# A change to a kernel

A Trainium2 kernel in raw Bass. Each change is traced through the code before it is run; then its result is given, and at the end why.

## The inputs

From the reference program:

~~~python
kernel_name = 'mk_gnn_ffn_d1_gnn_r8_b8a4d5'
~~~

The reference program's inputs, by name, type and shape:

~~~text
x: float32 [1250, 768]
src: int32 [41250]
dst: int32 [41250]
L0_gnn_W1: float32 [768, 768]
L0_gnn_att_src1: float32 [768]
L0_gnn_att_dst1: float32 [768]
L0_gnn_b1: float32 [768]
L0_gnn_W2: float32 [768, 768]
L0_gnn_att_src2: float32 [768]
L0_gnn_att_dst2: float32 [768]
L0_gnn_b2: float32 [768]
L0_ffn_Wqkv: float32 [768, 2304]
L0_ffn_Wproj: float32 [768, 768]
L0_ffn_Wrouter: float32 [768, 8]
L0_ffn_W1: float32 [8, 768, 384]
L0_ffn_W2: float32 [8, 384, 768]
L0_ffn_ln1_g: float32 [768]
L0_ffn_ln1_b: float32 [768]
L0_ffn_ln2_g: float32 [768]
L0_ffn_ln2_b: float32 [768]
~~~

## The kernel

This version passes the check below. Parts that the changes do not touch are left out, as marked.

~~~python
import math
import numpy as np
import concourse.bass as bass
from concourse import mybir
from contextlib import ExitStack
N = 1250
P = 125
T = N // P
D = 768
KD = D // 128
HALF = D // 2
EDGES = 41250
H = 12
HD = D // H
NE = 8
FF = 384
# ... lines 17 to 21 left out
GQ = 250
# ... lines 23 to 26 left out
BANK = 512
S = 128
TILES = (2 * N + NE * (S - 1)) // S
ROW = D + NE
# ... lines 31 to 104 left out
        self.eng, self.sem, self.base, self.turn, self.n = eng, sem, 0, 0, 0
    def did(self, ins):
        ins.then_inc(self.sem, 1)
        self.n += 1
    def wait(self):
        self.eng.wait_ge(self.sem, self.turn + (self.base + self.n))
    def loop(self, i, per):
        self.base, self.n, self.turn, self.per = self.base + self.n, 0, i * per, per
    def end(self, turns):
        assert self.n == self.per, (self.n, self.per)
        self.base, self.n, self.turn = self.base + turns * self.per, 0, 0
def build(nc, x, src, dst, gw1, gas1, gad1, gb1, gw2, gas2, gad2, gb2,
# ... lines 117 to 130 left out
    def put(name, shape, dt, at=None):
        n = int(np.prod(shape[1:])) * size[dt]
        n = (n + 31) // 32 * 32
        if at is None:
            at = top[0]
            top[0] += n
        put.end = at + n
        assert base + put.end <= nc.sbuf_usable_end, (name, put.end)
        return nc.alloc_sbuf_tensor_at(name, shape, dt, offset=base + at)
    ident = put("ident", [128, 128], f32)
# ... lines 141 to 148 left out
    MROW = top[0]
# ... lines 150 to 152 left out
    mrow = put("mrow", [T, P], f32r, at=MROW)
    assert put.end <= top[0]
    mcol = put("mcol", [P, 2, T], f32)
# ... lines 156 to 226 left out
    digit = put("digit", [128, 3, NCOLS], f32, at=put.end)
# ... lines 228 to 237 stand in the diff
    XT = FREE
    xthi = put("xthi", [128, KD, N], f32r, at=XT)
    xtlo = put("xtlo", [128, KD, N], f32r, at=put.end)
    VAT = put.end
    val = put("val", [P, H // 2, T, 128], f32, at=VAT)
# ... lines 243 to 245 left out
    q2 = put("q2", [128, 2, N], f32r, at=put.end)
# ... lines 247 to 251 left out
    wqst = put("wqst", [128, 2, KD, 128], f32, at=put.end)
# ... lines 253 to 262 stand in the diff
    oxlo = put("oxlo", [128, 2, D - 18], f32r, at=put.end)
# ... lines 264 to 266 left out
    wrst = put("wrst", [128, KD, NE], f32, at=put.end)
# ... lines 268 to 273 stand in the diff
    ythi = put("ythi", [128, KD, P], f32r, at=put.end)
    ytlo = put("ytlo", [128, KD, P], f32r, at=put.end)
    RINGS_END = put.end
    xg = put("xg", [S, 2, ROW], f32, at=RINGS)
# ... lines 278 to 292 left out
    both = put("both", [P, T, NE], f32, at=put.end)
# ... lines 294 to 310 left out
    index = put("index", [S, 2, TILES], i32, at=put.end)
    later = put("later", [S, 2, TILES], f32, at=put.end)
# ... lines 313 to 320 stand in the diff
    eslot = put("eslot", [S, TILES], i32, at=put.end)
    reach = put("reach", [S, TILES, NE + 1], f32, at=put.end)
    w1hi = put("w1hi", [128, 2, KD, FF], f32r, at=XT)
    w1lo = put("w1lo", [128, 2, KD, FF], f32r, at=put.end)
# ... lines 325 to 339 left out
    with ctx:
        ps = ctx.enter_context(nc.psum_tensor("ps", [128, 8 * BANK], f32))
        sems = {}
        def sem(name):
            if name not in sems:
                sems[name] = ctx.enter_context(nc.semaphore(name))
            return sems[name]
        def bank(b, rows=128, cols=BANK):
            return ps[0:rows, b * BANK:b * BANK + cols]
# ... lines 349 to 367 left out
        def alone(eng):
            eng.sem_inc(sem("passed"), 1)
# ... lines 370 to 379 left out
        def load_split_sp(sp, n, dram, stage, chunks):
            for k in chunks:
                if k >= 2:
                    sp.wait_ge(sem("w_lo"), KD * n + k - 1)
                sp.dma_start(stage[:, k % 2, :], dram[k * 128:(k + 1) * 128, :]).then_inc(sem(f"w_in{k % 2}"), 16)
        def split_act(act, n, stage, hi, chunks=range(KD)):
            for k in chunks:
                act.wait_ge(sem(f"w_in{k % 2}"), 16 * (KD // 2 * n + k // 2 + 1))
                act.activation(hi[:, k, :], stage[:, k % 2, :], ACT.Copy).then_inc(sem("w_hi"), 1)
        def split_pool(pool, n, stage, hi, lo, chunks=range(KD)):
            for k in chunks:
                pool.wait_ge(sem("w_hi"), KD * n + k + 1)
# ... lines 392 to 408 left out
            last.then_inc(sem("tile_raw"), 1)
# ... lines 410 to 415 left out
                pe.wait_ge(sem("tile_yfree"), T + t + 1)
# ... lines 417 to 422 left out
            last.then_inc(sem("tile_y"), 1)
# ... lines 424 to 439 left out
            act.wait_ge(sem("tile_raw"), T + t + 3)
            act.wait_ge(sem("tile_y"), T + t + 1)
            act.activation(halves(txhi2[:, t % 2, :]), two(0, 128, 3 * P), ACT.Relu).then_inc(sem("tile_hi"), 1)
        def result2(act, t):
            act.wait_ge(sem("tile_y"), T + t + 3)
# ... lines 445 to 491 left out
                .then_inc(sem("tile_yfree"), 1)
# ... lines 493 to 515 left out
        def product_score2(dve, k):
            if k == 0:
                dve.wait_ge(sem("att_in"), 64)
            dve.wait_ge(sem("w_hi"), KD + k + 1)
# ... lines 520 to 565 left out
        def v_turn(pe, t):
# ... lines 567 to 574 left out
            last.then_inc(sem("tile_raw"), 1)
        def v_half(pe, t, h):
            u = t % 2
            if t == h == 0:
                pe.wait_ge(sem("w_lo"), 3 * KD)
            if h == 0:
                pe.wait_ge(sem("tile_lo"), 2 * T + t + 3)
                if t < 2:
                    pe.wait_ge(sem("agg_read"), 2 * T + t + 1)
                else:
# ... lines 585 to 591 stand in the diff
            act.wait_ge(sem("tile_raw"), 2 * T + t + 3)
            act.activation(xthi[:, :, t * P:(t + 1) * P].rearrange("p (a k) c -> p a k c", a=2),
                           two(t % 2 * 2, 128, 3 * P).rearrange("p a (k c) -> p a k c", k=3), ACT.Copy).then_inc(sem("tile_hi"), 1)
        def v_out(act, t):
            act.wait_ge(sem("tile_y"), 2 * T + t + 3)
            act.activation(val[:, :, t, :].rearrange("p (a r) c -> p a r c", a=2),
                           two(4 + 2 * (t % 2), P, HALF).rearrange("p a (r c) -> p a r c", c=128), ACT.Copy)\
                .then_inc(sem("tile_yfree"), 1)
        def v_lower(dve, t):
            dve.wait_ge(sem("tile_hi"), 2 * T + t + 1)
            dve.tensor_tensor(xtlo[:, :, t * P:(t + 1) * P].rearrange("p (a k) c -> p a k c", a=2),
                              two(t % 2 * 2, 128, 3 * P).rearrange("p a (k c) -> p a k c", k=3),
                              xthi[:, :, t * P:(t + 1) * P].rearrange("p (a k) c -> p a k c", a=2).bitcast(f32),
                              ALU.subtract).then_inc(sem("tile_lo"), 1)
# ... lines 606 to 624 left out
        def source_row1(act, n):
# ... lines 626 to 628 left out
            act.activation(srow[0:k, 0:rows], ps[0:k, SPARE:SPARE + rows], ACT.Copy).then_inc(sem("agg_esb"), 1)
# ... lines 630 to 639 left out
        def product_score1(dve, k):
            if k == 0:
                dve.wait_ge(sem("att_in"), 32)
            dve.wait_ge(sem("w_hi"), k + 1)
# ... lines 644 to 683 left out
            pe.wait_ge(sem("tile_yfree"), T * (n + 1) + 1)
            sums(0, 0, range(T - 1))
            pe.wait_ge(sem("tile_yfree"), T * (n + 1) + 2)
# ... lines 687 to 734 left out
        def leaky(dve, n, t):
            dve.wait_ge(sem("agg_raw"), t + (T * n + 1))
            if n == 0 and t == 1:
                dve.wait_ge(sem("tile_y"), T + 2)
# ... lines 739 to 759 left out
        def agg_dve(dve, order, n, before, finish, after):
            def maximum(t):
                far_max(dve, order, n, t)
                shift_sum(dve, order, n, t)
                shift(dve, order, n, t)
            def step(k):
# ... lines 766 to 783 left out
            maximum(2)
            for k in range(T + 3):
                step(k)
            dve.wait_ge(sem("agg_w"), T * (n + 1))
# ... lines 788 to 793 stand in the diff
        NUM_AT = ((8, 13, 18, 22), (9, 13, 18, 22))
# ... lines 795 to 800 stand in the diff
        def by_pool(j):
# ... lines 802 to 808 left out
        def attention_pe(pe):
            pe.sem_inc(sem("pv"), PV0)
            def project(p, between=None, ahead=None):
                pe.wait_ge(sem("wq_lo"), p + 2)
                if not isinstance(p, int):
                    pe.wait_ge(sem("m_set"), 3 * p)
                for m in range(2):
                    for c, (at, n) in enumerate(CHUNKS):
                        if m:
# ... lines 818 to 826 left out
            def rough(p, e, t):
                if t == 0:
                    pe.wait_ge(sem("q_lo"), 2 * p + e + 1)
# ... lines 830 to 858 stand in the diff
                    o = ps[0:P, (3 + b) * BANK + z * GQ:(3 + b) * BANK + (z + 1) * GQ]
                    pe.matmul(o, kst[:, e, kt * P:(kt + 1) * P], qst[:, e, g * GQ:(g + 1) * GQ],
                              start=True, stop=False)
                    last = pe.matmul(o, k2[:, e, kt * P:(kt + 1) * P], q2[:, e, g * GQ:(g + 1) * GQ],
                                     start=False, stop=True)
                last.then_inc(sem("st"), 1)
            def weighted(p, e, j):
# ... lines 866 to 868 left out
                if kp == 0:
                    pe.wait_ge(sem("o_row"), 2 * NG * p + (NG * e + g + 1))
                    if not (isinstance(p, int) and p == H // 2 - 1 and NG * e + g >= NG + 2):
# ... lines 872 to 887 stand in the diff
                for j in range(LAG):
                    scores(p, e, j)
# ... lines 890 to 897 stand in the diff
                    scores(p, e, j)
                    aside(j - 0.5)
                    weighted(p, e, j - LAG)
                    aside(j)
# ... lines 902 to 904 left out
            def pair(p, last):
                head(p, 0, (p, 1))
                if not last:
                    tail(p, 0, (UNITS - 3, UNITS - 2))
                    project(p + 1, lambda: tail(p, 0, (UNITS - 1,)), lambda: start(p, 1))
                    head(p, 1, (p + 1, 0))
                    start(p + 1, 0, lambda j: weighted(p, 1, UNITS - LAG + j))
                else:
                    start(p, 1, lambda j: weighted(p, 0, UNITS - LAG + j))
                    head(p, 1, None)
                    tail(p, 1)
            for i in range(T - 2):
                v_turn(pe, i + 1)
                v_half(pe, i // 2, i % 2)
            v_turn(pe, T - 1)
            v_half(pe, T // 2 - 1, 0)
            pe.wait_ge(sem("tile_lo"), 3 * T + 2)
            project(0)
# ... lines 923 to 936 stand in the diff
                act.wait_ge(sem("wq_in"), 32 * p + 32)
                if not isinstance(p, int) or p > 0:
                    act.wait_ge(sem("qk_raw"), 6 * p)
                act.activation(wqhi[:, :, :, :].rearrange("p m k c -> p (m k c)"),
                               wqst[:, :, :, :].rearrange("p m k c -> p (m k c)"), ACT.Copy).then_inc(sem("wq_hi"), 1)
            def set_raw(p, chunks=range(6)):
                if (not isinstance(p, int) or p > 0) and chunks[0] == 0:
                    act.wait_ge(sem("qk_split"), 2 * p)
                for j in chunks:
# ... lines 946 to 948 left out
                    act.activation(raw[:, m, at:at + n], bank(c, 128, n), ACT.Copy).then_inc(sem("raw_set"), 1)
            def set_k(p, e):
                r = 64 * e
                act.wait_ge(sem("raw_set"), 6 * p + 6)
                act.wait_ge(sem("q_hi"), 2 * p + e + 1)
                act.activation(kst[64 - r:128 - r, e, :], raw[r:r + 64, 1, :], ACT.Copy).then_inc(sem("kst_set"), 1)
            def set_q(p, e):
                r = 64 * e
                act.activation(q2[r:r + 64, e, :], qst[r:r + 64, e, :].bitcast(f32), ACT.Copy).then_inc(sem("q2_set"), 1)
            def set_m(p, e, i):
                r = 64 * (1 - e)
                act.wait_ge(sem("m_raw"), 3 * p + (2 * e + i + 1))
                if i == 0:
# ... lines 962 to 971 stand in the diff
                    act.wait_ge(sem("v_set"), 2 * p + 2)
                b = (6 + (NG * e + g) % 2) * BANK
                act.activation(outt[64 * e:64 * e + HD, ds(p, 1), g * GQ:(g + 1) * GQ].rearrange("c o q -> c (o q)"),
                               ps[0:HD, b:b + GQ], ACT.Copy).then_inc(sem("o_part"), 1)
            def exps(p, e, between):
                for j in range(UNITS):
# ... lines 978 to 980 left out
                    act.activation(prhi[:, n % RING, :], bank(3 + n % 3, P, 2 * GQ), ACT.Exp, scale=float(HD) ** -0.5)
                    wait_lo(act, p, e, j - place(e, j)[1])
                    act.activation(prob[:, n % 3, :], bank(3 + n % 3, P, 2 * GQ), ACT.Exp, scale=float(HD) ** -0.5)\
                        .then_inc(sem("exp"), 1)
# ... lines 985 to 994 stand in the diff
                else:
                    for k in range(KD):
                        (steps, more)[k // 3][5 * (k % 3) + 9] = lambda k=k: split_act(act, 3, wpst, wphi, (k,))
                for g, j in enumerate(NUM_AT[0]):
                    steps[j] = lambda g=g: numerators(p, 0, g)
                if not isinstance(p, int) or p > 0:
                    steps[4] = lambda: numerators(p - 1, 1, NG - 1)
                exps(p, 0, steps)
                if not last:
                    for g, j in enumerate(NUM_AT[1]):
                        more[j] = lambda g=g: numerators(p, 1, g)
                    set_raw(p + 1, (0,))
                    numerators(p, 0, NG - 1)
                    set_raw(p + 1, range(1, 5))
                else:
                    more[4] = lambda: numerators(p, 0, NG - 1)
                    for t in range(2):
                        more[O_HI_AT[t]] = lambda t=t: o_hi(act, t)
                exps(p, 1, more)
            act.sem_inc(sem("exp"), 3)
            act.sem_inc(sem("o_part"), 2)
            for t in range(T // 2 - 1):
# ... lines 1017 to 1019 left out
                v_out(act, t)
                if t == 2:
                    split_qk(0)
            set_raw(0)
# ... lines 1024 to 1034 stand in the diff
            pair(H // 2 - 1, True)
        def lower_part(eng, p, e, j, done):
# ... lines 1037 to 1046 left out
                last.then_inc(sem("wq_lo"), 1)
        def attention_dve(dve, order):
            dve.sem_inc(sem("o_row"), 2)
            dve.sem_inc(sem("pr_lo"), 3)
            dve.wait_ge(sem("set_pool"), HEADS_CLEAR)
            def split(p, e, step):
                r = 64 * e
                if step == 0:
                    dve.wait_ge(sem("raw_set"), 6 * p + 3)
                    if not isinstance(p, int) or p > 0:
                        dve.wait_ge(sem("st"), PAIR * p + (UNITS * e - UNITS))
                    dve.tensor_copy(qst[r:r + 64, e, :], raw[r:r + 64, 0, :]).then_inc(sem("q_hi"), 1)
                elif step == 1:
                    dve.wait_ge(sem("raw_set"), 6 * p + 6)
                    dve.tensor_copy(kst[r:r + 64, e, :], raw[r:r + 64, 1, :]).then_inc(sem("k_hi"), 1)
                elif step == 2:
                    dve.wait_ge(sem("q_hi"), 2 * p + e + 1)
                    dve.tensor_tensor(qst[64 - r:128 - r, e, :], raw[r:r + 64, 0, :], qst[r:r + 64, e, :].bitcast(f32),
                                      ALU.subtract).then_inc(sem("q_lo"), 1)
                else:
                    dve.wait_ge(sem("k_hi"), 2 * p + e + 1)
                    dve.tensor_tensor(k2[r:r + 64, e, :], raw[r:r + 64, 1, :], kst[r:r + 64, e, :].bitcast(f32),
                                      ALU.subtract).then_inc(sem("qk_split"), 1)
            def maximum(p, e, t):
                dve.wait_ge(sem("rough"), 20 * p + (10 * e + t + 1))
                dve.tensor_reduce(mcol[:, e, t:t + 1], ps[0:P, 0:N], AX.X, ALU.max, negate=True).then_inc(sem("max"), 1)
            def pv_done(p, e, g):
                dve.wait_ge(sem("pv"), PAIR * p + (UNITS * e + 5 * g + 5 + PV0))
                if e == g == 0:
                    dve.wait_ge(sem("v_set"), 2 * p + 2)
# ... lines 1077 to 1079 left out
            def outputs(p, e, g):
                b = pv_done(p, e, g)
                dve.tensor_copy(zt[64 * e:64 * e + HD, g * GQ:(g + 1) * GQ], ps[HD:2 * HD, b:b + GQ]).then_inc(sem("o_row"), 1)
            def last_outputs(p, g):
# ... lines 1084 to 1088 left out
                dve.tensor_tensor(heads(p, 1, g), ps[0:HD, b:b + GQ], z, ALU.mult).then_inc(sem("o_row"), 1)
# ... lines 1090 to 1093 left out
            def quotients(p, g, both):
                order.wait()
                dve.wait_ge(sem("o_part"), 2 * NG * p + (g + 3))
                dve.tensor_tensor(heads(p, 0, g), heads(p, 0, g), zt[0:HD, g * GQ:(g + 1) * GQ], ALU.mult)
                if both:
                    last = dve.tensor_tensor(heads(p - 1, 1, g), heads(p - 1, 1, g), zt[HD:2 * HD, g * GQ:(g + 1) * GQ], ALU.mult)
                if isinstance(p, int) and p == H // 2 - 1 and g >= len(LAST_AT):
                    last.then_inc(sem("late_rows"), 1)
# ... lines 1102 to 1109 stand in the diff
                        ending(OUT_AT[e].index(j))
                    if j in steps:
                        steps[j]()
            def turn(p, both):
                steps = {LOWER_QK_AT[m]: lambda m=m: lower_qk(dve, p + 1, m) for m in range(2)}
                steps[LOWER_K2_AT] = lambda: split(p, 1, 3)
                head(p, 0, (p, 1), steps, lambda g: outputs(p, 0, g))
                for g in range(NG):
                    if g == 2:
                        outputs(p, 0, NG - 1)
                    inverse(p, g, both)
                    quotients(p, g, both)
                split(p + 1, 0, 0)
                split(p + 1, 0, 2)
                head(p, 1, (p + 1, 0), {SPLIT_AT: lambda: split(p + 1, 0, 1), SPLIT_AT + 1: lambda: split(p + 1, 0, 3)},
                     lambda g: outputs(p, 1, g))
                for step in (0, 2, 1):
                    split(p + 1, 1, step)
                outputs(p, 1, NG - 1)
            def last_turn(p):
                head(p, 0, (p, 1), {LOWER_K2_AT: lambda: split(p, 1, 3)}, lambda g: outputs(p, 0, g))
                outputs(p, 0, NG - 1)
                steps = {j: lambda g=g: inverse(p, g, True) for g, j in enumerate(LAST_AT)}
                steps.update({j + 2: lambda g=g: quotients(p, g, True) for g, j in enumerate(LAST_AT)})
                steps.update({j: lambda t=t: o_lo(dve, t) for t, j in enumerate(O_LO_AT)})
                head(p, 1, None, steps, lambda g: last_outputs(p, g))
                last_outputs(p, NG - 1)
                for g in range(len(LAST_AT), NG):
                    inverse(p, g, True)
                    quotients(p, g, True)
# ... lines 1140 to 1148 stand in the diff
                turn(i + 1, True)
            order.end(H // 2 - 2)
            last_turn(H // 2 - 1)
        def o_hi(act, t):
            if t >= 2:
                act.wait_ge(sem("o_y"), t - 1)
            act.wait_ge(sem("o_row"), NG * (H - 1) + (t // 2 + 3))
# ... lines 1156 to 1165 left out
        def o_pe(pe):
            def product(t):
                u = t % 2
                if t == 0:
                    pe.wait_ge(sem("exp"), PAIR * H // 2 + 3)
                if t == 1:
                    pe.wait_ge(sem("o_row"), NG * H + 2)
                pe.wait_ge(sem("o_lo"), t + 1)
                if t >= 2:
                    pe.wait_ge(sem("o_read"), t - 1)
# ... lines 1176 to 1183 left out
            def turn(t):
                if t == T - 1:
                    pe.wait_ge(sem("n2_row"), T)
                else:
                    pe.wait_ge(sem("n2_row"), t + 1)
                if t >= 1:
                    pe.wait_ge(sem("rows_lo"), t)
                for k in range(KD):
                    if t == T - 1 and k == KD // 2:
                        last.then_inc(sem("tile_raw"), 1)
                        pe.wait_ge(sem("n2_row"), T + 1)
                    at = k // 3 * BANK + k % 3 * P
                    last = pe.transpose(ps[:, at:at + P], xnr[:, t % 2, k * 128:(k + 1) * 128], ident[0:P, 0:P])
                last.then_inc(sem("rows_raw"), 1)
# ... lines 1198 to 1218 left out
            pe.wait_ge(sem("o_read"), T - 1)
# ... lines 1220 to 1238 left out
        def experts_pe(pe):
            def turn(j):
                pe.wait_ge(sem(f"g_in{j % 4}"), 16 * (j // 4 + 1))
                pe.wait_ge(sem("rows_lo"), T + j)
                for k in range(KD):
                    at = k // 3 * BANK + k % 3 * S
                    last = pe.transpose(ps[:, at:at + S], rows(j)[:, k * 128:(k + 1) * 128], ident[:, :])
                last.then_inc(sem("rows_raw"), 1)
# ... lines 1247 to 1293 left out
        def _(sp):
# ... lines 1295 to 1324 left out
            def weights2(k):
                if k < 2:
                    sp.wait_ge(sem("tile_y"), T + 2)
# ... lines 1328 to 1330 left out
                sp.dma_start(wst[:, k % 2, :], gw2[k * 128:(k + 1) * 128, :]).then_inc(sem(f"w_in{k % 2}"), 16)
# ... lines 1332 to 1335 left out
            def row_in(t):
# ... lines 1337 to 1341 left out
                else:
                    sp.wait_ge(sem("tile_raw"), T + t + 1)
# ... lines 1344 to 1365 left out
            sp.wait_ge(sem("tile_y"), 2 * T + 2)
# ... lines 1367 to 1377 left out
            def v_in(t):
                if t >= 3:
                    sp.wait_ge(sem("tile_raw"), 2 * T + t)
# ... lines 1381 to 1383 left out
            def load_qk(p):
                sp.wait_ge(sem("wq_lo"), p + 1)
                for m in range(2):
                    sp.dma_start(wqst[:, m, :, :], wqkv.rearrange("(k r) c -> r k c", r=128)[:, :, ds(m * D + p * 128, 128)])\
                        .then_inc(sem("wq_in"), 16)
# ... lines 1389 to 1395 stand in the diff
            for t in range(T - 2):
# ... lines 1397 to 1408 left out
            def m_row(p, e):
                r = 64 * (1 - e)
                tiles = TURNED_M[1 - e][0]
                sp.wait_ge(sem("m_set"), 3 * p + (2 * e + 1))
                sp.dma_start(q2[r:r + 1, e, 0:tiles * P].bitcast(f32).rearrange("o (t c) -> o t c", t=tiles),
                             mrow[0:tiles, :].bitcast(f32)).then_inc(sem("m_in"), 16)
# ... lines 1415 to 1425 left out
            sp.wait_ge(sem("qk_raw"), 6 * (H // 2))
# ... lines 1427 to 1433 left out
            sp.dma_start(row2[:, 0, :], bcast(ln2g)).then_inc(sem("lnrow_in"), 16)
            sp.wait_ge(sem("w_lo"), 4 * KD)
# ... lines 1436 to 1451 stand in the diff
            sp.dma_start(xg_d.rearrange("(t p) c -> p t c", p=P)[:, :, D:ROW], gate[:, :, :]).then_inc(sem("gates_out"), 16)
# ... lines 1453 to 1464 left out
        def _(pool):
# ... lines 1466 to 1470 left out
            pool.sem_inc(sem("set_pool"), 1)
# ... lines 1472 to 1477 left out
            pool.sem_inc(sem("set_pool"), 1)
            order.did(pool.iota(iota[:, :], [[1, COUNTS_IN_ROW]], base=0, channel_multiplier=0, allow_small_or_imprecise_dtypes=True))
            order.wait()
            pool.sem_inc(sem("set_pool"), 1)
# ... lines 1482 to 1490 left out
            pool.sem_inc(sem("set_pool"), 1)
# ... lines 1492 to 1500 left out
            pool.sem_inc(sem("set_pool"), 1)
            pool.sem_inc(sem("wq_lo"), 1)
            def set_v(p, e, part):
                values = val[:, ds(p, 1), :, HD * e:HD * (e + 1)].rearrange("p o t c -> p (o t) c")
# ... lines 1505 to 1515 stand in the diff
                    if by_pool(j):
                        lower_part(pool, p, e, j, "pr_lo_pool")
                    if j in steps:
                        steps[j]()
            pool.sem_inc(sem("pr_lo_pool"), 3)
# ... lines 1521 to 1525 left out
            order.did(pool.memset(k2[64:65, 0, :].bitcast(f32), 1.0))
# ... lines 1527 to 1541 stand in the diff
            head(H // 2 - 1, 0, steps)
            head(H // 2 - 1, 1, more)
# ... lines 1544 to 1563 left out
            pool.sem_inc(sem("route_consts"), 1)
            for t in range(T):
                u = t % 2
                pool.wait_ge(sem("o_read"), t + 1)
# ... lines 1568 to 1591 left out
            pool.sem_inc(sem("marked"), 1)
# ... lines 1593 to 1607 left out
        def _(pe):
            pe.sem_inc(sem("tile_raw"), 2)
            pe.sem_inc(sem("tile_y"), 2)
# ... lines 1611 to 1626 left out
                last.then_inc(sem("tile_raw"), 1)
# ... lines 1628 to 1632 left out
                            pe.wait_ge(sem("w_hi"), k + 1)
# ... lines 1634 to 1642 left out
                    last.then_inc(sem("tile_y"), 1)
# ... lines 1644 to 1647 left out
                    pe.wait_ge(sem("tile_yfree"), t + 1)
# ... lines 1649 to 1654 left out
                    last.then_inc(sem("tile_y"), 1)
# ... lines 1656 to 1672 left out
            def tile_all(j):
                pe.wait_ge(sem("cnt_read"), j + 1)
                for h in range(DIGITS):
# ... lines 1676 to 1678 left out
                    def turn(r, first, last):
                        for u in range(8):
                            pe.wait_ge(sem("ohg_ready"), r * 8 + (ALL_STEPS * c + u + 1))
                            pe.matmul(bank(3, P, PACK), ohdg[:, u % 4, :], ohsg[:, u % 4, :],
                                      start=first and u == 0, stop=last and u == 7).then_inc(sem("ohg_free"), 1)
# ... lines 1684 to 1709 left out
                                    pe.wait_ge(sem("tile_yfree"), T + 1 + (i > 0))
# ... lines 1711 to 1733 left out
        def _(act):
# ... lines 1735 to 1753 left out
                act.wait_ge(sem("tile_raw"), t + 1)
# ... lines 1755 to 1759 left out
                act.wait_ge(sem("tile_raw"), t + 3)
                if t in SOURCES_AT:
                    source_row1(act, SOURCES_AT.index(t))
                act.wait_ge(sem("tile_y"), t + 1)
                act.activation(halves(txhi[:, t % 2, :]), two(0, 128, 3 * P), ACT.Copy).then_inc(sem("tile_hi"), 1)
            def result1(t):
                act.wait_ge(sem("tile_y"), t + 3)
# ... lines 1767 to 1781 left out
                act.activation(whi2[:, k, :], wst[:, k % 2, :], ACT.Copy).then_inc(sem("w_hi"), 1)
# ... lines 1783 to 1790 left out
                act.activation(whi[:, k, :], wall[:, k, :], ACT.Copy).then_inc(sem("w_hi"), 1)
# ... lines 1792 to 1874 left out
            def ahead(k):
                if k == 2:
# ... lines 1877 to 1883 stand in the diff
                    v_higher(act, 1)
# ... lines 1885 to 1888 left out
            def last_hi():
                act.wait_ge(sem("logit_raw"), T - 1)
                act.wait_ge(sem("tile_raw"), 3 * T + 3)
# ... lines 1892 to 1906 left out
            act.activation(wrhl[:, :, 0:NE], wrst[:, :, :], ACT.Copy).then_inc(sem("route_act"), 1)
# ... lines 1908 to 1916 left out
            def split_w1(j):
# ... lines 1918 to 1920 left out
                act.activation(w1hi[:, j % 2, :, :].rearrange("p k c -> p (k c)"),
                               w1all[:, ds(e, 1), :, :].rearrange("p o k c -> p (o k c)"), ACT.Copy).then_inc(sem("w1_hi"), 1)
# ... lines 1923 to 1937 left out
            def gelu(j):
# ... lines 1939 to 1941 left out
                act.activation(gel[:, :], bank(2, S, FF), ACT.Gelu).then_inc(sem("gelu"), 1)
            def ht_hi(j):
# ... lines 1944 to 1946 left out
                act.activation(hthi[:, :, :].rearrange("p f c -> p (f c)"), bank(3, 128, KF * S), ACT.Copy).then_inc(sem("ht_hi"), 1)
# ... lines 1948 to 1955 left out
            act.wait_ge(sem("w1_in"), 16 * NE)
# ... lines 1957 to 1982 left out
        def _(dve):
            order = Order(dve, sem("dve_order"))
            dve.sem_inc(sem("tile_lo"), 2)
            dve.sem_inc(sem("tile_yfree"), 2)
# ... lines 1987 to 2018 left out
                dve.wait_ge(sem("w_hi"), k + 1)
# ... lines 2020 to 2037 left out
                    .then_inc(sem("tile_yfree"), 1)
# ... lines 2039 to 2047 left out
                dve.wait_ge(sem("w_hi"), KD + k + 1)
# ... lines 2049 to 2069 left out
            def tile_all(j):
                for h in range(DIGITS):
                    c = DIGITS * j + h
                    nodes = iota[:, :].rearrange("p (c four) -> p c four", four=DIGITS)[:, :, h]
                    def turn(r, first):
                        for u in range(8):
                            dve.wait_ge(sem("ohg_free"), r * 8 + (ALL_STEPS * c + u + 5))
                            if first and u == 0:
                                s_col = d_col = selfc[:, j:j + 1]
                            else:
                                q = r * 8 + (u - 1)
                                s_col, d_col = edge[:, 0, ds(q, 1)], edge[:, 1, ds(q, 1)]
                            dve.tensor_scalar(ohdg[:, u % 4, :], iota[:, j * P:(j + 1) * P], d_col, None, ALU.is_equal)
                            dve.tensor_scalar(ohsg[:, u % 4, :], nodes, s_col, None, ALU.is_equal).then_inc(sem("ohg_ready"), 1)
# ... lines 2084 to 2203 left out
            dve.tensor_scalar(flag[0:1, 0:1], ps[0:1, 2 * BANK:2 * BANK + 1], 0.0, None, ALU.is_gt).then_inc(sem("start_dve"), 1)
# ... lines 2205 to 2216 left out
            with dve.Else():
                order.n = at_branch
                dve.memset(ps[0:P, 2 * BANK:4 * BANK], 0.0).then_inc(sem("cleared"), 1)
# ... lines 2220 to 2244 left out
            def finish2(t, u):
# ... lines 2246 to 2248 left out
                dve.sem_inc(sem("agg_read"), 1)
                dve.sem_inc(sem("x1_row"), 1)
# ... lines 2251 to 2261 left out
                    dve.wait_ge(sem(f"xres_in{u}"), 32 * ((k - 2) // 2 + 1))
                    order.did(dve.tensor_tensor(xres[:, u, :], xres[:, u, :], brow[:, :], ALU.add))
# ... lines 2264 to 2270 stand in the diff
                if k in (T, T + 1):
# ... lines 2272 to 2283 left out
            def residual(t):
# ... lines 2285 to 2292 left out
                dve.sem_inc(sem("o_read"), 1)
                moments(row, u, 0, "c")
            def last_residual():
# ... lines 2296 to 2305 left out
                dve.sem_inc(sem("o_read"), 1)
# ... lines 2307 to 2316 left out
            def last_lo():
                dve.wait_ge(sem("tile_hi"), 3 * T + 1)
                dve.tensor_tensor(ytlo[:, 0:3, :], bank(0, 128, 3 * P).rearrange("p (k c) -> p k c", k=3),
                                  ythi[:, 0:3, :].bitcast(f32), ALU.subtract).then_inc(sem("tile_lo"), 1)
                dve.wait_ge(sem("rows_hi"), T)
                dve.tensor_tensor(ytlo[:, 3:KD, :], bank(1, 128, 3 * P).rearrange("p (k c) -> p k c", k=3),
                                  ythi[:, 3:KD, :].bitcast(f32), ALU.subtract).then_inc(sem("rows_lo"), 1)
            def top(t):
# ... lines 2325 to 2329 left out
                dve.sem_inc(sem("logit_read"), 1)
# ... lines 2331 to 2390 left out
            tiles, cum, first, limit = (ecol[:, c, :] for c in range(4))
# ... lines 2392 to 2531 left out
~~~

## The check

Each version is built for the chip and then run in the instruction-level simulator with its race detector on. The run must end, and the outputs must be finite and agree with the reference within bounds. A version can fail by a data race, a semaphore race, a deadlock, NaN or inf, wrong values, a read of memory that it has not written, or a refusal by the build. The simulator fills memory that was never written with NaN and refuses most reads of bytes that still belong to an earlier tile. The race detector takes semaphore waits and drains, with what follows from them, as order. Queue order serves between TensorE's matmuls and transposes, except in the row-tile case below; on another engine it does not order a compute instruction's write after an earlier compute instruction's read, whatever the distance. It also counts as data races, when nothing orders them, two engines on one PSUM bank and 32-partition quadrant, reads included; two matmuls from different row tiles of one tiling mode into one bank and quadrant; and two Pool instructions in which different Q7 cores both read or both write the same 16 partitions, the cores being counted from each operand's start partition. A wait on an engine's compute instruction covers its earlier compute instructions. Most reads of SBUF or PSUM bytes last written under another tensor's name are refused, padding included.

## Change 1, to the kernel above

~~~diff
--- before.py
+++ after.py
@@ -228,10 +228,10 @@
     xres = put("xres", [P, 2, D], f32, at=W2AT)
     xab = put("xab", [P, D], f32, at=put.end)
     xnb = put("xnb", [P, D], f32, at=put.end)
-    wvhi = put("wvhi", [128, KD, D], f32r, at=put.end)
     WVAT = put.end
-    wvst = put("wvst", [128, KD, D], f32, at=WVAT)
-    wvlo = put("wvlo", [128, KD, D], f32r, at=WVAT)
+    wv = put("wv", [128, 2, 2, KD, HALF], f32r, at=WVAT)
+    wvs = put("wvs", [128, 2, 2, KD, HALF], f32, at=WVAT)
+    VTIN = put.end
     vtin = put("vtin", [P, 3, D], f32, at=put.end)
     lnrow = put("lnrow", [P, 2, D], f32, at=ATT)
     GRAPH_TOP = top[0]
@@ -253,10 +253,13 @@
     prob = put("prob", [P, 3, 2 * GQ], f32, at=put.end)
     prhi = put("prhi", [P, RING, 2 * GQ], f32r, at=put.end)
     prlo = put("prlo", [P, RING, 2 * GQ], f32r, at=put.end)
-    vhi = put("vhi", [P, 2, T, 128], f32r, at=put.end)
-    vlo = put("vlo", [P, 2, T, HD], f32r, at=put.end)
+    vhi1 = put("vhi1", [P, T, 128], f32r, at=put.end)
+    vlo1 = put("vlo1", [P, T, HD], f32r, at=put.end)
     zt = put("zt", [128, N], f32, at=put.end)
-    ATT_END = put.end
+    assert put.end <= VTIN
+    vhi0 = put("vhi0", [P, T, 128], f32r, at=VTIN)
+    vlo0 = put("vlo0", [P, T, HD], f32r, at=put.end)
+    vhi, vlo = (vhi0, vhi1), (vlo0, vlo1)
     wphi = put("wphi", [128, KD, D], f32r, at=XT)
     wplo = put("wplo", [128, KD, D], f32r, at=put.end)
     oxhi = put("oxhi", [128, 2, D - 18], f32r, at=put.end)
@@ -268,6 +271,7 @@
     wrhl = put("wrhl", [128, KD, 2 * NE], f32r, at=put.end)
     assert put.end <= VAT
     w1all = put("w1all", [128, NE, KD, FF], f32, at=HEADS)
+    xain1 = put("xain1", [P, D], f32, at=put.end - 4 * KD * FF)
     RINGS = put.end
     accr = put("accr", [P, 2, D], f32, at=RINGS)
     xnr = put("xnr", [P, 2, D], f32, at=put.end)
@@ -313,8 +317,7 @@
     twice = put("twice", [P, T], f32, at=put.end)
     marked = put("marked", [P, 2, T], f32, at=put.end)
     mark16 = put("mark16", [P, 2 * T], f16, at=put.end)
-    xain1 = put("xain1", [P, D], f32, at=max(ATT_END, put.end))
-    xg3 = put("xg3", [S, ROW], f32, at=put.end - 4 * D)
+    xg3 = put("xg3", [S, ROW], f32, at=put.end)
     gslot = put("gslot", [S, TILES], f32, at=put.end)
     gjunk = put("gjunk", [S, 2, NE], f32, at=put.end)
     upto = put("upto", [S, NE], i32, at=put.end)
@@ -585,7 +588,7 @@
                     pe.wait_ge(sem("tile_yfree"), 2 * T + t + 1)
             for k in range(KD):
                 last = three(pe, bank(4 + 2 * u + h, P, HALF), xthi[:, k, t * P:(t + 1) * P], xtlo[:, k, t * P:(t + 1) * P],
-                             wvhi[:, k, h * HALF:(h + 1) * HALF], wvlo[:, k, h * HALF:(h + 1) * HALF], k == 0, k == KD - 1)
+                             wv[:, h, 0, k, :], wv[:, h, 1, k, :], k == 0, k == KD - 1)
             if h == 1:
                 last.then_inc(sem("tile_y"), 1)
         def v_higher(act, t):
@@ -788,6 +791,7 @@
         PV0 = UNITS + RING
         PAIR = 2 * UNITS
         ROUGH_AT = ((3, 5, 7, 9, 11, 13, 15, 17, 19, 21), (6, 8, 9.5, 11, 12.5, 14, 15.5, 17, 20, 21.5))
+        FIRST_ROUGH_AT, FIRST_MAXIMA_AT = (2.5,) + ROUGH_AT[0][1:], 4
         OUT_AT = ((9, 13, 19, 23), (8, 14, 19, 23))
         MAXIMA_AT = ((23,), (18.5, 23))
         TURNED_M = ((T,), (8, T))
@@ -795,6 +799,12 @@
         O_HI_AT, O_LO_AT = (18, 21), (20, 24)
         LAST_AT = (1, 5, 10)
         SPLIT_AT, SET_K_AT, SET_Q_AT, SPLIT_QK_AT, LOWER_QK_AT, LOWER_K2_AT = 2, (0, 3), 7, 9, (12, 14), 17
+        def first(p, e):
+            return isinstance(p, int) and p == 0 and e == 0
+        def maxima_bank(p, e, i):
+            return (3, 7)[i] if first(p, e) else 0
+        def rough_at(p, e):
+            return FIRST_ROUGH_AT if first(p, e) else ROUGH_AT[e]
         def place(e, j):
             n = UNITS * e + j
             return n % 3, 2 if n < 2 else 3
@@ -830,29 +840,33 @@
                     pe.wait_ge(sem("k_hi"), 2 * p + e + 1)
                     pe.wait_ge(sem("kst_set"), 2 * p + e + 1)
                     pe.wait_ge(sem("raw_set"), 6 * p + 6)
-                    if e == 1:
+                    if e == 1 and first(p, 0):
+                        pe.wait_ge(sem("max"), T)
+                    elif e == 1:
                         pe.wait_ge(sem("m_set"), 3 * p + 2)
                 else:
                     pe.wait_ge(sem("max"), 20 * p + 10 * e + t)
-                    if e == 0 and t == TURNED_M[1][0]:
+                    if e == 0 and t == TURNED_M[1][0] and not first(p, e):
                         pe.wait_ge(sem("m_set"), 3 * p + 1)
                 for c, (a, b) in enumerate(((0, 512), (512, 1024), (1024, N))):
                     last = pe.matmul(bank(c, P, b - a), qst[:, e, t * P:(t + 1) * P],
                                      kst[:, e, a:b], start=True, stop=True)
                 last.then_inc(sem("rough"), 1)
             def maxima(p, e, i):
-                tiles = TURNED_M[1 - e][i]
+                tiles, b = TURNED_M[1 - e][i], maxima_bank(p, e, i) * BANK
                 pe.wait_ge(sem("max"), 20 * p + 10 * e + tiles)
                 if i == 0:
-                    last = pe.transpose(ps[0:tiles, 0:P], mcol[:, e, 0:tiles], ident[0:P, 0:P])
+                    last = pe.transpose(ps[0:tiles, b:b + P], mcol[:, e, 0:tiles], ident[0:P, 0:P])
                 else:
                     for t in range(TURNED_M[1 - e][0], T):
-                        at = (t - TURNED_M[1 - e][0]) * P
+                        at = b + (t - TURNED_M[1 - e][0]) * P
                         last = pe.transpose(ps[0:1, at:at + P], mcol[:, e, t:t + 1], ident[0:P, 0:P])
                 last.then_inc(sem("m_raw"), 1)
             def scores(p, e, j):
                 g, kp = j // 5, j % 5
                 b, ago = place(e, j)
+                if first(p, e) and j * GQ == 5 * TURNED_M[1][0] * P:
+                    pe.wait_ge(sem("m_set"), 2)
                 pe.wait_ge(sem("exp"), PAIR * p + (UNITS * e + j - ago + 1 + 3))
                 for z in range(2):
                     kt = 2 * kp + z
@@ -872,16 +886,18 @@
                         pe.wait_ge(sem("o_part"), 2 * NG * p + (NG * e + g + 1))
                 if j == 0:
                     pe.wait_ge(sem("v_set"), 2 * p + e + 1)
+                if j == 5 and first(p, e):
+                    pe.wait_ge(sem("m_set"), 2)
                 b = (6 + (NG * e + g) % 2) * BANK
                 for z in range(2):
                     kt = 2 * kp + z
                     hi, lo = prhi[:, r, z * GQ:(z + 1) * GQ], prlo[:, r, z * GQ:(z + 1) * GQ]
-                    pe.matmul(ps[:, b:b + GQ], vhi[:, e, kt, :], hi, start=kt == 0, stop=False)
-                    pe.matmul(ps[0:HD, b:b + GQ], vlo[:, e, kt, :], hi, start=False, stop=False)
-                    last = pe.matmul(ps[:, b:b + GQ], vhi[:, e, kt, :], lo, start=False, stop=kt == T - 1)
+                    pe.matmul(ps[:, b:b + GQ], vhi[e][:, kt, :], hi, start=kt == 0, stop=False)
+                    pe.matmul(ps[0:HD, b:b + GQ], vlo[e][:, kt, :], hi, start=False, stop=False)
+                    last = pe.matmul(ps[:, b:b + GQ], vhi[e][:, kt, :], lo, start=False, stop=kt == T - 1)
                 last.then_inc(sem("pv"), 1)
             def start(p, e, between=lambda j: None):
-                pe.wait_ge(sem("m_set"), 3 * p + (e + 2))
+                pe.wait_ge(sem("m_set"), 1 if first(p, e) else 3 * p + (e + 2))
                 pe.wait_ge(sem("m_in"), 32 * p + (16 * e + 16))
                 pe.wait_ge(sem("qk_split"), 2 * p + (e + 1))
                 pe.wait_ge(sem("q2_set"), 2 * p + (e + 1))
@@ -890,8 +906,10 @@
                     between(j)
             def head(p, e, other):
                 def aside(at):
-                    if other is not None and at in ROUGH_AT[e]:
-                        rough(*other, ROUGH_AT[e].index(at))
+                    if other is not None and at in rough_at(p, e):
+                        rough(*other, rough_at(p, e).index(at))
+                    if first(p, e) and at == FIRST_MAXIMA_AT:
+                        maxima(0, 0, 1)
                     if other is not None and at in MAXIMA_AT[e]:
                         maxima(*other, MAXIMA_AT[e].index(at))
                 for j in range(LAG, UNITS):
@@ -923,14 +941,15 @@
             v_half(pe, T // 2 - 1, 1)
             for t in range(T):
                 rough(0, 0, t)
+                if t == T - 1:
+                    pe.wait_ge(sem("tile_yfree"), 3 * T + 1)
+                    start(0, 0)
+                v_half(pe, (T + t) // 2, t % 2)
                 if t == TURNED_M[1][0] - 1:
                     maxima(0, 0, 0)
-                v_half(pe, (T + t) // 2, t % 2)
-            maxima(0, 0, 1)
-            pe.wait_ge(sem("tile_yfree"), 3 * T + 2)
-            start(0, 0)
-            with pe.Fori(0, H // 2 - 1) as p:
-                pair(p, False)
+            pair(0, False)
+            with pe.Fori(0, H // 2 - 2) as i:
+                pair(i + 1, False)
             pair(H // 2 - 1, True)
         def attention_act(act):
             def split_qk(p):
@@ -962,10 +981,10 @@
                     if e == 1 or not isinstance(p, int) or p > 0:
                         act.wait_ge(sem("m_in"), 32 * p + 16 * e)
                     tiles = TURNED_M[1 - e][0]
-                    act.activation(mrow[0:tiles, :], bank(0, tiles, P), ACT.Copy).then_inc(sem("m_set"), 1)
+                    act.activation(mrow[0:tiles, :], bank(maxima_bank(p, e, i), tiles, P), ACT.Copy).then_inc(sem("m_set"), 1)
                 else:
                     at = P * TURNED_M[1 - e][0]
-                    act.activation(q2[r:r + 1, e, at:N], bank(0, 1, N - at), ACT.Copy).then_inc(sem("m_set"), 1)
+                    act.activation(q2[r:r + 1, e, at:N], bank(maxima_bank(p, e, i), 1, N - at), ACT.Copy).then_inc(sem("m_set"), 1)
             def numerators(p, e, g):
                 act.wait_ge(sem("pv"), PAIR * p + (UNITS * e + 5 * g + 5 + PV0))
                 if e == g == 0:
@@ -985,10 +1004,15 @@
                     if j in between:
                         between[j]()
             def pair(p, last):
-                steps = {SET_K_AT[0]: lambda: set_k(p, 1), SET_Q_AT: lambda: set_q(p, 1), MAXIMA_AT[0][0]: lambda: set_m(p, 1, 0)}
+                steps = {SET_Q_AT: lambda: set_q(p, 1), MAXIMA_AT[0][0]: lambda: set_m(p, 1, 0)}
                 more = {}
+                if first(p, 0):
+                    steps[1] = lambda: v_out(act, T - 1)
+                    steps[math.ceil(FIRST_MAXIMA_AT) + 1] = lambda: set_m(0, 0, 1)
+                else:
+                    steps[SET_K_AT[0]] = lambda: set_k(p, 1)
                 if not last:
-                    steps[SPLIT_QK_AT] = lambda: split_qk(p + 1)
+                    steps[6 if first(p, 0) else SPLIT_QK_AT] = lambda: split_qk(p + 1)
                     more = {LAG - 1: lambda: set_raw(p + 1, (5,)), SET_K_AT[1]: lambda: set_k(p + 1, 0),
                             SET_Q_AT: lambda: set_q(p + 1, 0), math.ceil(MAXIMA_AT[1][0]): lambda: set_m(p + 1, 0, 0),
                             MAXIMA_AT[1][1]: lambda: set_m(p + 1, 0, 1)}
@@ -1024,11 +1048,11 @@
             set_k(0, 0)
             v_out(act, T // 2 - 1)
             set_q(0, 0)
-            for t in range(T // 2, T):
-                if t == T - 1:
+            for t in range(T // 2, T - 1):
+                if t == T - 2:
                     set_m(0, 0, 0)
                 v_out(act, t)
-            set_m(0, 0, 1)
+            set_k(0, 1)
             pair(0, False)
             with act.Fori(0, H // 2 - 2) as i:
                 pair(i + 1, False)
@@ -1102,8 +1126,8 @@
             def head(p, e, other, steps, ending):
                 for j in range(UNITS):
                     for at in (j - 0.5, j):
-                        if other is not None and at in ROUGH_AT[e]:
-                            maximum(*other, ROUGH_AT[e].index(at))
+                        if other is not None and at in rough_at(p, e):
+                            maximum(*other, rough_at(p, e).index(at))
                     if not by_pool(j):
                         lower_part(dve, p, e, j, "pr_lo")
                     if j in OUT_AT[e]:
@@ -1140,9 +1164,10 @@
             for step in range(4):
                 split(0, 0, step)
             for t in range(T):
+                if t == T - 1:
+                    for step in (0, 2, 1):
+                        split(0, 1, step)
                 maximum(0, 0, t)
-            for step in (0, 2, 1):
-                split(0, 1, step)
             turn(0, False)
             with dve.Fori(0, H // 2 - 2) as i:
                 order.loop(i, NG)
@@ -1389,7 +1414,7 @@
             x_in(0)
             x_in(1)
             for k in range(KD):
-                sp.dma_start(wvst[:, k, :], wqkv[k * 128:(k + 1) * 128, 2 * D:3 * D]).then_inc(sem(f"w_in{k % 2}"), 16)
+                sp.dma_start(wvs[:, :, 1, k, :], wqkv[k * 128:(k + 1) * 128, 2 * D:3 * D].rearrange("r (h c) -> r h c", h=2)).then_inc(sem(f"w_in{k % 2}"), 16)
             sp.wait_ge(sem("scored"), scores2(T, 0))
             sp.dma_start(lnrow[:, 0, :], bcast(ln1g)).then_inc(sem("lnrow_in"), 16)
             sp.dma_start(lnrow[:, 1, :], bcast(ln1b)).then_inc(sem("lnrow_in"), 16)
@@ -1436,16 +1461,20 @@
             sp.dma_start(row2[:, 1, :], bcast(ln2b)).then_inc(sem("lnrow_in"), 16)
             leave(sp, "sync")
             enter(sp, "sync", PH_ATT)
+            def w1_in(e):
+                sp.dma_start(w1all[:, e, :, :], w1.rearrange("e (k r) f -> e r k f", r=128)[e, :, :, :]).then_inc(sem("w1_in"), 16)
             for t in range(T):
                 u = t % 2
-                if t < NE:
-                    sp.dma_start(w1all[:, t, :, :], w1.rearrange("e (k r) f -> e r k f", r=128)[t, :, :, :]).then_inc(sem("w1_in"), 16)
+                if t < NE - 1:
+                    w1_in(t)
                 if t + 2 < T:
                     sp.wait_ge(sem("o_read"), t + 1)
                     residual_in(t + 2)
                 sp.wait_ge(sem("n2_row"), t + 1 if t < T - 1 else T + 1)
                 for a, b in CUTS:
                     sp.dma_start(xg_d[t * P + a:t * P + b, 0:D], xnr[a:b, u, :]).then_inc(sem(f"xg_out{u}"), 16)
+            sp.wait_ge(sem("o_read"), T)
+            w1_in(NE - 1)
             for u in range(2):
                 sp.wait_ge(sem(f"xg_out{u}"), 16 * T)
             sp.wait_ge(sem("route_dve"), GATES)
@@ -1505,11 +1534,11 @@
                 if part == 0:
                     pool.wait_ge(sem("pv"), PAIR * p + (UNITS * e - UNITS + PV0))
                     alone(pool)
-                    pool.tensor_copy(vhi[:, e, :, 0:HD], values).then_inc(sem("v_hi"), 1)
+                    pool.tensor_copy(vhi[e][:, :, 0:HD], values).then_inc(sem("v_hi"), 1)
                 else:
                     pool.wait_ge(sem("v_hi"), 2 * p + (e + 1))
                     alone(pool)
-                    pool.tensor_tensor(vlo[:, e, :, :], values, vhi[:, e, :, 0:HD].bitcast(f32), ALU.subtract)\
+                    pool.tensor_tensor(vlo[e][:, :, :], values, vhi[e][:, :, 0:HD].bitcast(f32), ALU.subtract)\
                         .then_inc(sem("v_set"), 1)
             def head(p, e, steps):
                 for j in range(UNITS):
@@ -1527,15 +1556,32 @@
             order.did(pool.memset(k2[0:1, 1, :].bitcast(f32), 1.0))
             order.wait()
             pool.sem_inc(sem("set_pool"), 1)
-            pool.wait_ge(sem("tile_y"), 3 * T + 2)
-            order.did(pool.memset(vhi[:, :, :, HD:].bitcast(f32), 1.0))
-            order.wait()
-            pool.wait_ge(sem("tile_yfree"), 3 * T + 2)
-            set_v(0, 0, 0)
-            set_v(0, 0, 1)
-            with pool.Fori(0, H // 2 - 1) as p:
-                head(p, 0, {0: lambda: set_v(p, 1, 0), 5: lambda: set_v(p, 1, 1)})
+            def first_values(a, b):
+                order.wait()
+                order.did(pool.tensor_copy(vhi0[:, a:b, 0:HD], val[:, 0, a:b, 0:HD]))
+                order.wait()
+                alone(pool)
+                order.did(pool.tensor_tensor(vlo0[:, a:b, :], val[:, 0, a:b, 0:HD], vhi0[:, a:b, 0:HD].bitcast(f32), ALU.subtract))
+                order.wait()
+            def last_values():
+                pool.wait_ge(sem("tile_yfree"), 3 * T + 2)
+                first_values(T - 1, T)
+                pool.sem_inc(sem("v_hi"), 1)
+                pool.sem_inc(sem("v_set"), 1)
+            def ones_set():
+                order.did(pool.memset(vhi1[:, :, HD:].bitcast(f32), 1.0))
+                order.wait()
+                set_v(0, 1, 0)
+            pool.wait_ge(sem("tile_raw"), 3 * T + 2)
+            order.did(pool.memset(vhi0[:, :, HD:].bitcast(f32), 1.0))
+            pool.wait_ge(sem("tile_yfree"), 3 * T + 1)
+            first_values(0, T - 1)
+            def turn(p, steps):
+                head(p, 0, steps)
                 head(p, 1, {0: lambda: set_v(p + 1, 0, 0), 5: lambda: set_v(p + 1, 0, 1)})
+            turn(0, {0: last_values, 2: ones_set, 5: lambda: set_v(0, 1, 1)})
+            with pool.Fori(0, H // 2 - 2) as i:
+                turn(i + 1, {0: lambda: set_v(i + 1, 1, 0), 5: lambda: set_v(i + 1, 1, 1)})
             steps, more = {0: lambda: set_v(H // 2 - 1, 1, 0), 5: lambda: set_v(H // 2 - 1, 1, 1)}, {}
             for k in range(KD):
                 (steps, more)[k // 3][5 * (k % 3) + 10] = lambda k=k: split_pool(pool, 3, wpst, wphi, wplo, (k,))
@@ -1877,7 +1923,7 @@
                     for m in range(2):
                         act.wait_ge(sem(f"w_in{m}"), 16 * (KD // 2 * 3))
                 if 0 <= k - 2 < KD:
-                    act.activation(wvhi[:, k - 2, :], wvst[:, k - 2, :], ACT.Copy).then_inc(sem("w_hi"), 1)
+                    act.activation(wv[:, :, 0, k - 2, :], wvs[:, :, 1, k - 2, :], ACT.Copy).then_inc(sem("w_hi"), 1)
                 if k == T:
                     v_higher(act, 0)
                 if k == T + 1:
@@ -2264,7 +2310,7 @@
             def after2(k):
                 if 0 <= k - 3 < KD:
                     dve.wait_ge(sem("w_hi"), KD * 2 + k - 2)
-                    dve.tensor_tensor(wvlo[:, k - 3, :], wvst[:, k - 3, :], wvhi[:, k - 3, :].bitcast(f32),
+                    dve.tensor_tensor(wv[:, :, 1, k - 3, :], wvs[:, :, 1, k - 3, :], wv[:, :, 0, k - 3, :].bitcast(f32),
                                       ALU.subtract).then_inc(sem("w_lo"), 1)
                 if T - 3 <= k < T:
                     v_affine(dve, k - (T - 3))
~~~

### Trace

1. Hunks in order.
 - `wvhi/wvst/wvlo` become `wv` and `wvs`, [128,2,2,KD,HALF] at WVAT, with `VTIN` named after them.
 - `vhi/vlo` split: head 1 stays in the attention area, head 0 moves to VTIN over `vtin`.
 - `xain1` moves to the end of `w1all`, and `xg3` moves.
 - `v_half` reads `wv`.
 - Constants and helpers `FIRST_ROUGH_AT`, `first`, `maxima_bank`, `rough_at`.
 - `rough`, `maxima`, `scores`, `weighted`, `start`, `head` on TensorE: `m_set` waits, banks 3 and 7 for the first maxima.
 - Driver: `start(0, 0)` goes ahead of the last `v_half`; `pair(0, False)` is peeled out of the loop.
 - ScalarE: `set_m` banks, `pair` steps, `set_k(0, 1)`, late `v_out(T-1)`.
 - VectorE: `rough_at` and an earlier `split(0, 1, ...)`.
 - SP: `wvs` load, `w1_in(NE-1)` moved after the loop.
 - Pool: `set_v` names, `first_values`, `last_values`, `ones_set`, peeled turn.
 - ScalarE and VectorE splits of `wv`.

2. The `wv` layout. One half takes 2*6*384*4 = 18432 bytes, the whole 36864, the same as the two old tensors. The DMA writes `wvs[:, :, 1, k, :]`. ScalarE reads that name and writes `wv[:, :, 0, ...]`; VectorE reads `wvs` and writes `wv[:, :, 1, ...]` over the same bytes, in place; TensorE reads only `wv`. Names match at each read.

3. Do head 0's values collide with `vtin`? `vhi0` 5120 + `vlo0` 2560 = 7680 bytes, inside the 9216 of `vtin`. Pool waits `tile_raw` >= 3T+2. The count starts at 2 and `v_turn(t)` raises it to 2T+t+3, so 3T+2 is the last turn. The rows have then been transposed. Closed as far as printed.

4. Does `start(0, 0)` before `v_half(9, 1)` collide in PSUM? Scores use banks 3, 4, 5. `v_half(9, h)` uses 4+2*1+h = 6 and 7. Banks 4 and 5 hold tile 8, and the new `pe.wait_ge(sem("tile_yfree"), 3 * T + 1)` is the `v_out(8)` count (2T+8+3 = 3T+1). Bank 3 holds the first maxima, and `start` waits `m_set` >= 1, which is `set_m(0,0,0)`'s read. Ordered.

5. Is there a deadlock around the last `v_out`? PE issues the first units (LAG is at most 3, since 2.5 must be j-0.5); their `exp` waits are 2, 3, 3 against a preset of 3, so they go. Then `v_half(9,1)` runs; ScalarE reaches `steps[1]` after two units and does `v_out(9)`; Pool's `last_values` waits 3T+2 and then raises `v_set`; `weighted(0,0,0)` waits for it. No cycle.

6. Second maxima in bank 7: `aside(4)` follows `weighted(0,0,0)`, which waited `v_set` >= 1 and so `v_out(9)`. ScalarE reads at step 5. `weighted(0,0,5)`, the first use of bank 7, waits `m_set` >= 2. Scores of queries 1000 and up start at j = 20, since 20*250 = 5000 = 5*8*125, and wait `m_set` >= 2. Both closed.

7. Does `prlo` reach into half 1 of `wv` while `v_half(9,1)` reads it? `vhi1`+`vlo1`+`zt` take 5120+2560+5024 bytes below VTIN, against 18432 for the half, so the top of `prlo` may lie in it. The base and `RING` are in lines left out; not decided here. `vhi1` itself is written after the 3T+2 wait, in `ones_set`.

8. Pool counts: `sem_inc` of `v_hi` and `v_set` after `order.wait()` replace `set_v(0,0,*)`; `set_v(0,1,1)` then waits `v_hi` >= 2, which `set_v(0,1,0)` gives. Agreed.

9. SP: `xain1` now sits in expert 7's part of `w1all` (4*KD*FF bytes back from its end). `w1_in(7)` comes after `o_read` >= T, behind the last residual. Eight loads remain. Consistent.

10. Now the peeled `pair(0, False)` on TensorE. Formerly `pair(p, False)` ran only with a loop register, so `project(p + 1, ...)` had a non-int argument. Now the first trip calls `project(1, ...)` with a Python int. The unchanged body says `if not isinstance(p, int): pe.wait_ge(sem("m_set"), 3 * p)`. With p = 1 an int, the wait `m_set` >= 3 is not emitted. In the other helpers the test is `not isinstance(p, int) or p > 0`; here the `p > 0` part is absent.

11. What did that wait order? The third `m_set` is `set_m(0,1,0)`. `maxima_bank(0,1,0)` is 0, as `first(0,1)` is false. In `head(0,0,(0,1))`, `aside(23)` issues `maxima(0,1,0)`, transposing into bank 0. ScalarE reads bank 0 into `mrow` at step 23, after unit 23's Exp. PE then does scores 24, `weighted` 21, `tail` 22 and 23, and `project(1)`. With scores in banks 3 to 5 and outputs in 6 and 7, `project` has banks 0 to 2, where `set_raw` reads `bank(c, 128, n)`.

12. Can another wait stand in? `wq_lo` >= 3 is met by `lower_qk` near steps 12 and 14. Scores 24 wait only on exponents up to unit 21. `weighted(0,0,23)` needs unit 23's exponent and lower part, and that increment is attached to the Exp which precedes `set_m` on ScalarE, so it does not cover the read. Unit 24 would cover it, but its `tail` is handed to `project` as `between`, and where that is called stands in lines 818 to 826. The printed wait was the only explicit guard for the first product into bank 0.

13. In the later trips `pair(i + 1)` keeps the register and so keeps the wait; only trip 0 loses it. The Trainium skill's PSUM page says that two engines on one bank and quadrant at once collide, and the detector asks for an order, not for lucky timing.

14. Forecast: the layout, early start and Pool sequence close where printed, save the undecided `prlo` extent. The fault met first is `project(1)` writing bank 0 without an order after ScalarE's `set_m(0,1,0)` read, a data race that does not depend on the schedule. The remaining doubt is an unseen wait inside `project`.

Verdict before the run: it fails with a data race (chance of passing: 12 in 100).

### Result

The version failed with a data race.

~~~text
PsumBankConflict: PSUM bank conflict (core 0): PE WRITE(ps) and the earlier Activation READ(ps) both use PSUM bank 0, partitions 0-31, and nothing orders them: the earlier instruction is Activation instruction #717 and engine PE is only synchronized with Activation instructions through #716.
Prior Instruction I-15323 : ACT Activation wait:S[m_in]>=16 out=[dt.float32r@mrow_61_set:[[125, 10], [1, 125]]] in=[dt.float32@ps_set:[[4096, 10], [1, 125]], 0, 1, 0] func=ActivationFunctionType.Copy  update:S[m_set]++1
Current Instruction I-9652 :  PE Matmult wait:S[wq_lo]>=3 out=[dt.float32@ps_set:[[4096, 128], [1, 418]]] in=[dt.float32r@xthi_121_set:[[7500, 128], [1, 418]], dt.float32r@wqhi_130_set:[[1536, 128], [1, 128]]] start_tensor_calc=True stop_tensor_calc=False tile_size=(128, 128) tile_position=(0, 0) 
~~~

## Trying a fix

Steps 10 to 12 found this fault. Activation instruction #717, copying bank 0 into `mrow` over 10 partitions after `m_in` >= 16, is `set_m(0, 1, 0)`. The PE Matmult with `wq_lo` >= 3 and 418 columns is `project(1)`'s first product, missing `m_set` >= 3.

~~~diff
--- before.py
+++ after.py
@@ -821,5 +821,5 @@
             def project(p, between=None, ahead=None):
                 pe.wait_ge(sem("wq_lo"), p + 2)
-                if not isinstance(p, int):
+                if not isinstance(p, int) or p > 0:
                     pe.wait_ge(sem("m_set"), 3 * p)
                 for m in range(2):
~~~

`project(1)` now waits for `m_set` >= 3, the increment of `set_m(0, 1, 0)`, so its write to bank 0 follows the read. `project(0)` still has no such wait. No cycle is seen: ScalarE reaches that copy after unit 23's exponents, whose scores and `maxima(0, 1, 0)` TensorE has already issued. The remaining risk is a fault that this one hid, chiefly `prlo` reaching into `wv`, whose extent rests on left-out lines. Chance of passing: 80 in 100.

The patched version failed with a data race.

~~~text
RaceCondition: Single-core race (core 0)
WRITE(w1all_150) without proper synchronization with prior op READ(accr_152) that updates sum_out0 to 80, but this WRITE only waited on sum_out0 >= 64. Both are SDMA packets (numbered per (queue, engine) ring, over the whole run, in the order their producers registered them): prior is packets on SWDGE queue 0 (qPoolDynamic) engines 0,1,2,3,4,5,6,7,8,9,10,11,12,13,14,15 (#8 on engine 0); current is packets on HWDGE queue of SP (qSPDynamicHW) engines 0,1,2,3,4,5,6,7,8,9,10,11,12,13,14,15 (#267 on engine 0): different DMA queues, and nothing but a waited semaphore orders packets across queues. Re [cut]
[cut]
~~~

### A second try, on top of the first

The first fault is gone; another that it hid now shows. In the printed part of the cut message, SP's write of `w1all` waited on `sum_out0` >= 64, while the Pool queue's read of `accr` raises it to 80. These should be disjoint. The change puts `xain1`, 4 * 768 = 3072 bytes, 4 * KD * FF = 9216 bytes before the end of `w1all`, and `put` then resets `put.end`. So `RINGS = put.end` falls 6144 bytes inside expert 7's part, and `accr`, 6144 bytes, fills that rest. `w1_in(NE - 1)` waits for `o_read`, which covers `xain1` but not the store from `accr`. Step 9 missed this. `RINGS` has to be the end of `w1all`; taking it before `xain1` also frees the other ring tensors, where a longer wait would leave the overlap.

~~~diff
--- before.py
+++ after.py
@@ -272,6 +272,6 @@
     assert put.end <= VAT
     w1all = put("w1all", [128, NE, KD, FF], f32, at=HEADS)
-    xain1 = put("xain1", [P, D], f32, at=put.end - 4 * KD * FF)
     RINGS = put.end
+    xain1 = put("xain1", [P, D], f32, at=RINGS - 4 * KD * FF)
     accr = put("accr", [P, 2, D], f32, at=RINGS)
     xnr = put("xnr", [P, 2, D], f32, at=put.end)
~~~

`accr` and `xg` start at the end of `w1all` again, as before the change, so of these and `xain1` the last expert's load touches only `xain1`, whose reads `o_read` >= T likely covers. `xain1` keeps its address. The tensors chained after `RINGS` move up 6144 bytes, but `xg3` then ends no higher than in the passing version, so space should suffice. What remains is an overlap with the new attention layout, or a later fault not yet reached. Chance of passing: 80 in 100.

The patched version passed the check.

The runs confirm both hunks: the bank 0 conflict was gone after the first, and the check passed with both; the patched version was not run on a chip. It cures both faults and gives up no part of the change, only an overlap of `project(1)` with ScalarE's read. "the other ring tensors" is too wide: of those printed only `xg` shared the bytes; `xnr` already began at the end of `w1all`. Calling the `accr` read a "store" rests on left-out lines.

## Why change 1 failed

The deciding rule is that two engines on one bank and 32-partition quadrant need an order; it comes from the check and the Trainium skill's PSUM page. In the passing kernel every `project(p + 1, ...)` had a loop register, so the wait stood there. That page says the hardware neither stalls nor arbitrates: a colliding read mostly returns wrong data, with `PSUM_COLLISION`. A chip is exposed whenever the two overlap; not run.

The second fault falls under another rule: where tensors share bytes, a write of one has to be ordered after an earlier read of the other, and between different DMA queues only a waited semaphore gives that order. This comes from the message and from the Trainium skill's page on DMA. Before the change `RINGS = put.end` came straight after the `w1all` put, so the rings lay past the expert weights and the load needed no order with them.

The trace in hindsight. Steps 10 to 12 decided the first fault. The doubt left open in steps 12 and 14, an unseen wait inside `project`, is settled: PE knew Activation only through #716.

Step 9 is false where it says "Consistent": it follows `xain1` into expert 7's part but not the `RINGS = put.end` behind it. Step 14 is therefore also false where it says that the layout closes where printed, save `prlo`. The first run stopped before this second fault; the second run showed it, and the patched version does not have it. `xg`, 2 * 776 * 4 = 6208 bytes from the same start, reached into expert 7's weights too.

Step 7 stayed open because of left-out lines. The check passed with that layout unchanged, so it found no race between `prlo` and `wv`.

To carry over. When a trip is peeled out of a hardware loop, re-evaluate every `isinstance(p, int)` guard with the new integer arguments, p + 1 included, and list the waits that vanish. When a `put` is inserted before a `put.end` read, recompute the address taken.
